# A change to a kernel

A Trainium2 kernel in raw Bass for eight cores. Each change is traced through the code before it is run; then its result is given, and at the end why.

## The inputs

From the reference program:

~~~python
kernel_name = 'mk_prb_d1_jaxref_1024_48b3e3'
def setup_inputs(seed: int = 0):
    np.random.seed(seed)
    _w = jnp.asarray
    def _L0_attn_setup():
        import jax, jax.numpy as jnp
        import numpy as np
        B, L, D, N = (2, 2048, 1024, 16)
        H = D // N
        THETA = 10000.0
        def apply_rope(x):
            l, h = (x.shape[-2], x.shape[-1])
            freqs = THETA ** (-jnp.arange(0, h, 2, dtype=jnp.float32) / h)
            ang = jnp.arange(l, dtype=jnp.float32)[:, None] * freqs
            cos, sin = (jnp.cos(ang), jnp.sin(ang))
            x_even = x[..., 0::2]
            x_odd = x[..., 1::2]
            out_even = cos * x_even - sin * x_odd
            out_odd = sin * x_even + cos * x_odd
            return jnp.stack((out_even, out_odd), axis=-1).reshape(x.shape)
        key = jax.random.key(seed)
        ks = jax.random.split(key, 9)
        s = 0.02
        return {'x': jax.random.normal(ks[0], (B, L, D), dtype=jnp.float32), 'Wq': jax.random.normal(ks[1], (D, D), dtype=jnp.float32) * s, 'bq': jax.random.normal(ks[2], (D,), dtype=jnp.float32) * s, 'Wk': jax.random.normal(ks[3], (D, D), dtype=jnp.float32) * s, 'bk': jax.random.normal(ks[4], (D,), dtype=jnp.float32) * s, 'Wv': jax.random.normal(ks[5], (D, D), dtype=jnp.float32) * s, 'bv': jax.random.normal(ks[6], (D,), dtype=jnp.float32) * s, 'Wo': jax.random.normal(ks[7], (D, D), dtype=jnp.float32) * s, 'bo': jax.random.normal(ks[8], (D,), dtype=jnp.float32) * s, 'scale': jnp.ones((1,), dtype=jnp.float32) * H ** (-0.5)}
    _L0_attn_in = _L0_attn_setup()
    def _L0_ffn_setup():
        import jax, jax.numpy as jnp
        import numpy as np
        THRESHOLD = 0.1
        key = jax.random.key(seed)
        k1, k2, k3 = jax.random.split(key, 3)
        B, S, D, E = (4, 4096, 1024, 8)
        inputs = jax.random.normal(k1, (B, S, D), dtype=jnp.float32)
        gate_w = jax.random.normal(k2, (D, E), dtype=jnp.float32) * 0.02
        gate_b = jnp.zeros((E,), dtype=jnp.float32)
        expert_w = jax.random.normal(k3, (E, D, D), dtype=jnp.float32) * 0.02
        expert_b = jnp.zeros((E, D), dtype=jnp.float32)
        return {'inputs': inputs, 'gate_w': gate_w, 'gate_b': gate_b, 'expert_w': expert_w, 'expert_b': expert_b}
    _L0_ffn_in = _L0_ffn_setup()
    _d = {
        "L0_attn_x": _L0_attn_in["x"],
        "L0_attn_Wq": _L0_attn_in["Wq"],
        "L0_attn_bq": _L0_attn_in["bq"],
        "L0_attn_Wk": _L0_attn_in["Wk"],
        "L0_attn_bk": _L0_attn_in["bk"],
        "L0_attn_Wv": _L0_attn_in["Wv"],
        "L0_attn_bv": _L0_attn_in["bv"],
        "L0_attn_Wo": _L0_attn_in["Wo"],
        "L0_attn_bo": _L0_attn_in["bo"],
        "L0_attn_scale": _L0_attn_in["scale"],
        "L0_ffn_gate_w": _L0_ffn_in["gate_w"],
        "L0_ffn_gate_b": _L0_ffn_in["gate_b"],
        "L0_ffn_expert_w": _L0_ffn_in["expert_w"],
        "L0_ffn_expert_b": _L0_ffn_in["expert_b"],
    }
    _x0 = _d["L0_attn_x"]
    _d["L0_attn_x"] = jax.random.normal(jax.random.fold_in(jax.random.key(seed), 1), (16, 2048, 1024), dtype=_x0.dtype)
    del _x0
    return _d
~~~

## The kernel

This version passes the check below. Parts that the changes do not touch are left out, as marked.

~~~python
import numpy as np
from contextlib import ExitStack
import concourse.bass as bass
import concourse.mybir as mybir
from concourse.bass_utils import run_bass_kernel_spmd
F32 = mybir.dt.float32
BF16 = mybir.dt.bfloat16
AF = mybir.ActivationFunctionType
ALU = mybir.AluOpType
AX = mybir.AxisListType
BC = 2
L = 2048
DM = 1024
NH = 16
HD = 64
NP = 8
NWIN = 4
NT = 16
NFC = 8
NQ = 4
NSLOT = 160
NBETWEEN = 10
LAG_V = 1
NFIRST = 4
LAG_T = 2
LAG_W = 9
WIN0 = (0, 2, 6, 12)
def moment_slot(m):
    return m // 20 if m % 20 == 16 else None
def slot_list():
    return [(dc, win, ds) for dc in range(NP) for win in range(NWIN) for ds in range(2 * win + 2)]
def tail_steps(s):
    out = [("moe", p // 8, p % 8, tt) for p in range(NBETWEEN, 15) for tt in range(NT)]
    lag = LAG_W if s == 0 else NT
    for k in range(NT + lag):
        if k < NT:
            out.append(("moe", 1, 7, k))
        if s == 0 and 0 <= k - LAG_T < NT:
            out.append(("ln", 0, 0, k - LAG_T))
        if k == 5 and s == 0:
            out.append(("bv", 1, 0, 0))
        if 0 <= k - lag < NT:
            out.append(("wo", 1, 8, k - lag))
    if s == 0:
        for tt in range(NT):
            out.append(("v0", 0, 0, tt))
        out.append(("bv", 0, 0, 0))
    for tt in range(NT):
        out.append(("wo", 0, 8, tt))
    return out
def group_numbers():
    num = {}
    for s in range(BC):
        for p in range(NBETWEEN):
            for tt in range(NT):
                num[(s, p // 8, p % 8, tt)] = len(num)
        for kind, icol, e, tt in tail_steps(s):
            if kind in ("moe", "wo"):
                num[(s, icol, e, tt)] = len(num)
    return num
def build_program():
    nc = bass.Bass("TRN2", target_bir_lowering=False, detect_race_conditions=False,
                   dynamic_dma_scratch_size=8192)
    def din(name, shape):
        return nc.dram_tensor(name, list(shape), F32, kind="ExternalInput").ap()
    x_d = din("x", (BC, L, DM))
    wqk_d = din("wqk", (4, 128, 4096))
    wv_d = din("wv", (2, 128, NFC * 512))
    wex_d = din("wex", (9, 2, 128, NFC * 512))
    gw_d = din("gw", (128, 64))
    bqk_d = din("bqk", (128, 16))
    bvz_d = din("bvz", (128, NFC * 9))
    ebx_d = din("ebx", (128, DM))
    gb_d = din("gb", (128, 128))
    ct_d = din("ct", (128, L))
    st_d = din("stb", (128, L))
    tri_d = din("tri", (128, 256))
    idn_d = din("idn", (128, 128))
    e32_d = din("e32", (128, 32))
    eye_d = din("eye", (32, 4))
    scl_d = din("scl", (128, 1))
    out_d = nc.dram_tensor("out", [BC, L, DM], F32, kind="ExternalOutput").ap()
    part_d = nc.dram_tensor("part", [BC, L, 512], F32, kind="Internal").ap()
    rec_d = nc.dram_tensor("rec", [BC * NP, 2 * L], BF16, kind="Internal").ap()
    es = ExitStack()
    def sb(name, shape, dt):
        return es.enter_context(nc.sbuf_tensor("s_" + name, list(shape), dt))
    def sem(name):
        return es.enter_context(nc.semaphore(name))
    xnT = sb("xnT", (128, NFC * L), BF16)
    qo = sb("qo", (128, NP * L), BF16)
    kT = sb("kT", (128, NP * L), BF16)
    kTf = kT[:, :].bitcast(F32)
    qof = qo[:, :].bitcast(F32)
    vh = sb("vh", (128, NT * DM), BF16)
    vhf = vh[:, :].bitcast(F32)
    R1 = sb("R1", (128, 8192), F32)
    Ct = R1[:, 0:2048]
    St = R1[:, 2048:4096]
    tc = [R1[:, 4096 + i * 512: 4608 + i * 512] for i in range(4)]
    wvf = R1[:, 4096:8192]
    stg = R1[:, 6144:8192].bitcast(BF16)
    W = [sb("w0", (128, 4096), BF16), sb("w1", (128, 4096), BF16)]
    Z = sb("Z", (128, 8192), BF16)
    SM = Z[:, 6144:8192].bitcast(F32)
    XS = sb("XS", (128, 2048), F32)
    sqb = XS[:, :].bitcast(BF16)
    rb = sqb[:, 2048:4096]
    XT = sb("XT", (128, 2048), BF16)
    XTf = XT[:, :].bitcast(F32)
    ta = [(tc[0], tc[1]), (XTf[:, 0:512], XTf[:, 512:1024])]
    lg = XTf[:, 0:128]
    ge = XTf[:, 128:256]
    gw1 = XTf[:, 256:384]
    idb = sb("idb", (128, 128), BF16)
    tri = sb("tri", (128, 256), BF16)
    gws = sb("gws", (128, 64), BF16)
    e32 = sb("e32", (128, 32), BF16)
    bvz = sb("bvz", (128, NFC * 9), BF16)
    ones = sb("ones", (32, 128), BF16)
    one32 = sb("one32", (128, 32), BF16)
    ebx = sb("ebx", (128, DM), BF16)
    aug = sb("aug", (128, L), BF16)
    bqk = sb("bqk", (128, 16), F32)
    gbt = sb("gbt", (128, 128), F32)
    eye = sb("eye", (32, 4), F32)
    scl = sb("scl", (128, 1), F32)
    st12 = sb("st12", (128, 24), F32)
    mvar = sb("mvar", (128, 2 * NT), F32)
    lr1 = sb("lr1", (128, NT), F32)
    lr2 = sb("lr2", (128, NT), F32)
    warm = sb("warm", (128, 1), F32)
    rstd = sb("rstd", (128, NT), F32)
    nmr = sb("nmr", (128, NT), F32)
    stat = sb("stat", (64, 16), F32)
    sthi = sb("sthi", (32, 16), F32)
    stm = sb("stm", (32, 8), F32)
    stp = sb("stp", (32, 4), F32)
    dg = sb("dg", (32, 16), BF16)
    negm = sb("negm", (128, 16), F32)
    g16 = sb("g16", (128, 16), F32)
    g16r = sb("g16r", (128, 16), F32)
    wcol = sb("wcol", (128, 128), F32)
    wbf = sb("wbf", (128, 128), BF16)
    RS = sb("RS", (128, 128), F32)
    RT = sb("RT", (128, 32), F32)
    RR = sb("RR", (128, 32), BF16)
    P = [es.enter_context(nc.psum_tensor("P%d" % i, [128, 512], F32)) for i in range(8)]
    OP, SP = P[6], P[7]
    AI = AF.Identity
    GN = group_numbers()
    SLOTS = slot_list()
    def pt(m, kp, h):
        o = ((m % 3) * 4 + kp * 2 + h) * 512
        return Z[:, o:o + 512]
    def x_tile(s, tt):
        if s == 0:
            src = kTf if tt < 8 else qof
            return src[:, (tt % 8) * 1024:(tt % 8 + 1) * 1024]
        if tt == 0:
            return XS[:, 0:1024]
        src = kTf if tt <= NP else vhf
        return src[:, (tt - 1) % NP * 1024:((tt - 1) % NP + 1) * 1024]
    def done_in(m):
        return range(m - 1, m + 1) if m % 2 else range(0)
    s_id = sem("id")
    s_gw = sem("gw_")
    s_cb = sem("cb")
    s_cf = sem("cf")
    s_ms = sem("ms")
    s_wf = [sem("wf%d" % i) for i in range(4)]
    s_wc = sem("wc")
    s_wv = [sem("wv0"), sem("wv1")]
    s_w = [sem("wl0"), sem("wl1")]
    s_cs = sem("cs")
    s_x = [sem("x%d" % i) for i in range(NT)]
    s_bn = sem("bn")
    s_ag = sem("ag")
    s_ep = sem("ep")
    s_va = sem("va")
    s_rs = sem("rs")
    s_nm = sem("nm")
    s_xn = sem("xn")
    s_tp = sem("tp")
    s_xt = sem("xt")
    s_vp = sem("vp")
    s_ve = sem("ve")
    s_gl = sem("gl")
    s_pe = sem("pe")
    s_po = sem("po")
    s_t1 = sem("t1")
    s_t2 = sem("t2")
    s_t3 = sem("t3")
    s_t4 = sem("t4")
    s_re = sem("re")
    s_ro = sem("ro")
    s_sq = sem("sq")
    s_mv = [sem("mv0"), sem("mv1")]
    s_sp = sem("sp_")
    s_sr = sem("sr")
    s_scl = sem("scl_")
    s_m1 = sem("m1")
    s_m2 = sem("m2")
    s_m3 = sem("m3")
    s_m4 = sem("m4")
    s_rt = sem("rt")
    s_dg = sem("dg_")
    s_nb = sem("nb")
    s_ng = sem("ng")
    s_g = sem("g_")
    s_gx = sem("gx")
    s_wb = sem("wb")
    s_wt = sem("wt")
    s_wa = sem("wa")
    s_sc = sem("sc")
    s_ex = sem("ex")
    s_mk = sem("mk")
    s_av = sem("av")
    s_ob = sem("ob")
    s_sm = sem("sm")
    s_sd = [sem("sd0"), sem("sd1")]
    s_ra = sem("ra")
    s_rr = sem("rr")
    s_rd = sem("rd")
    s_rb = sem("rb_")
    s_on = sem("on")
    s_mo = sem("mo")
    s_hf = sem("hf")
    s_ac = sem("ac")
    s_ax = [sem("ax%d" % i) for i in range(4)]
    s_ps = [sem("ps0"), sem("ps1")]
    s_pl = [sem("pl%d" % i) for i in range(4)]
    s_bz = sem("bz")
    s_eb = sem("eb")
    s_o1 = sem("o1")
    s_o0 = sem("o0")
    def half_no(s, t, qd, half):
        return ((s * 2 + t) * NQ + qd) * 2 + half
    def item_no(s, t, qd, win):
        return ((s * 2 + t) * NQ + qd) * NWIN + win
    def load_no(s, kind, icol, e):
        if kind == "qk":
            return s * 22 + e
        return s * 22 + (4 + icol * 8 + e if e < 8 else 21 - icol)
    def sent_to(w):
        n = w // 4
        return (n * 6 + (2, 0, 6, 0)[w % 4]) if w % 2 == 0 else n * 8 + (0, 4, 0, 8)[w % 4]
    def sum_rows(win):
        return ((0, 0), (0, 1)) if win == 0 else ((0, 0), (0, 1), (1, 0), (1, 1))
    def win_no(s, dc, win):
        return (s * NP + dc) * NWIN + win
    def tensor_program(t):
        def transposes(s, tt):
            n = s * NT + tt
            t.wait_ge(s_xn, n + 1)
            if n >= 2:
                t.wait_ge(s_xt, n - 1)
            bank = P[2 + tt % 2][:, :].bitcast(BF16)
            for fc in range(NFC):
                mm = t.transpose(bank[:, fc * 128:(fc + 1) * 128],
                                 XT[:, (tt % 2) * 1024 + fc * 128:(tt % 2) * 1024 + (fc + 1) * 128],
                                 idb[:, :])
            mm.then_inc(s_tp, 1)
        def v_group(s, half, tt):
            g = s * 32 + half * NT + tt
            if g >= 2:
                t.wait_ge(s_ve, g - 1)
            if tt == 0:
                if g > 0:
                    t.wait_ge(s_wv[half], 16 * (s + half))
                if half == 1:
                    t.wait_ge(s_ve, g)
            bank = P[4 + tt % 2]
            for fc in range(NFC):
                if g == 0:
                    t.wait_ge(s_wc, fc + 1)
                mm = t.matmul(bank[:, 0:512], xnT[:, fc * L + tt * 128: fc * L + (tt + 1) * 128],
                              Z[:, half * 4096 + fc * 512: half * 4096 + fc * 512 + 512],
                              start=(fc == 0), stop=(fc == NFC - 1))
            mm.then_inc(s_vp, 1)
        def gate(s, tt):
            if s > 0 and tt == 0:
                t.wait_ge(s_ob, win_no(s, 0, 0))
                t.wait_ge(s_sm, win_no(s, 0, 0))
            for fc in range(NFC):
                mm = t.matmul(P[7][:, tt * 8:(tt + 1) * 8],
                              xnT[:, fc * L + tt * 128: fc * L + (tt + 1) * 128],
                              gws[:, fc * 8:(fc + 1) * 8], start=(fc == 0), stop=(fc == NFC - 1))
            if tt == NT - 1:
                mm.then_inc(s_gl, 1)
        def stats(h):
            t.wait_ge(s_sq, h + 1)
            if h > 0:
                t.wait_ge(s_sr, h)
            o = (h % 2) * 2048
            for eo in range(2):
                for w2 in range(2):
                    mm = t.matmul(P[6][32 * w2:32 * w2 + 32, 0:512], e32[:, :],
                                  sqb[:, o + eo * 1024 + w2 * 512: o + eo * 1024 + w2 * 512 + 512],
                                  start=(eo == 0), stop=(eo == 1))
            mm.then_inc(s_sp, 1)
        def wait_weights(ld):
            t.wait_ge(s_w[ld % 2], 16 * (ld // 2 + 1))
        def group(s, icol, e, tt):
            g = GN[(s, icol, e, tt)]
            bank = P[g % 2]
            if tt == 0:
                wait_weights(load_no(s, "ex", icol, e))
            if g >= 2:
                t.wait_ge(s_ac, g - 1)
            wsl = W[load_no(s, "ex", icol, e) % 2]
            src = xnT if e < 8 else qo
            if e == 8:
                t.wait_ge(s_wa, 2 * (s + 1))
                t.wait_ge(s_eb, 2 - icol)
                t.matmul(bank[:, 0:512], aug[:, tt * 128:(tt + 1) * 128],
                         ebx[:, icol * 512:(icol + 1) * 512], start=True, stop=False)
                if icol == 1 and tt == 0:
                    t.wait_ge(s_on, NP * (s + 1))
            for fc in range(NFC):
                mm = t.matmul(bank[:, 0:512], src[:, fc * L + tt * 128: fc * L + (tt + 1) * 128],
                              wsl[:, fc * 512:(fc + 1) * 512],
                              start=(fc == 0 and e < 8), stop=(fc == NFC - 1))
                if fc == NFC - 1:
                    mm.then_inc(s_mo, 1)
                yield
        def two_groups(s, j):
            p, ta = 2 * j // NT, 2 * j % NT
            icol, e = p // 8, p % 8
            ld = load_no(s, "ex", icol, e)
            g = GN[(s, icol, e, ta)]
            if ta == 0:
                wait_weights(ld)
            if g >= 2:
                t.wait_ge(s_ac, g)
            def part(tt, fc, lo, start):
                return t.matmul(P[tt % 2][:, 0:512],
                                xnT[lo:lo + 64, fc * L + tt * 128: fc * L + (tt + 1) * 128],
                                W[ld % 2][lo:lo + 64, fc * 512:(fc + 1) * 512],
                                start=start and fc == 0, stop=not start and fc == NFC - 1)
            for fc in range(NFC):
                part(ta, fc, 0, True)
                mb = part(ta + 1, fc, 64, True)
                if fc == NFC - 1:
                    mb.then_inc(s_hf, 1)
                yield
            t.wait_ge(s_hf, s * NSLOT // 2 + j + 1)
            for fc in range(NFC):
                ma = part(ta, fc, 64, False)
                mb = part(ta + 1, fc, 0, False)
                if fc == NFC - 1:
                    ma.then_inc(s_mo, 1)
                    mb.then_inc(s_mo, 1)
                yield
        def scores(s, m, kp):
            dc, win, ds = SLOTS[m]
            mg = s * NSLOT + m
            kc = ds * 2 + kp
            off = max(0, (kc - 4 * win) * 128)
            if mg > 0:
                t.wait_ge(s_ex, 2 * (mg - 1) + kp + 1)
            for h in range(2):
                mm = t.matmul(P[2 + kp * 2 + h][:, off:512],
                              kT[h * 64:h * 64 + 64, dc * L + kc * 128: dc * L + (kc + 1) * 128],
                              qo[h * 64:h * 64 + 64, dc * L + win * 512 + off: dc * L + (win + 1) * 512],
                              start=True, stop=True)
            mm.then_inc(s_sc, 1)
        def values(s, m):
            dc, win, ds = SLOTS[m]
            mg = s * NSLOT + m
            if ds == 0 and win_no(s, dc, win) > 0:
                t.wait_ge(s_ob, win_no(s, dc, win))
                t.wait_ge(s_sm, win_no(s, dc, win))
            for kp in range(2):
                kc = ds * 2 + kp
                off = max(0, (kc - 4 * win) * 128)
                t.wait_ge(s_ex, 2 * mg + kp + 1)
                if kc >= 4 * win:
                    t.wait_ge(s_mk, win_no(s, dc, win) * 4 + kc - 4 * win + 1)
                vb = kc * DM + dc * 128
                for q in range(4):
                    t.matmul(OP[q * 32:q * 32 + 32, off:512], vh[:, vb + q * 32:vb + q * 32 + 32],
                             pt(m, kp, q // 2)[:, off:512], start=kc == 0, stop=kc == 4 * win + 3)
            for kp in range(2):
                kc = ds * 2 + kp
                off = max(0, (kc - 4 * win) * 128)
                for h in range(2):
                    r = h * 32 if win == 0 else kp * 64 + h * 32
                    mm = t.matmul(SP[r:r + 32, off:512], one32[:, :], pt(m, kp, h)[:, off:512],
                                  start=ds == 0 and (kp == 0 or win > 0),
                                  stop=ds == 2 * win + 1 and (kp == 1 or win > 0))
            last = ds == 2 * win + 1
            if last:
                mm.then_inc(s_av, 1)
        t.wait_ge(s_id, 16)
        for s in range(BC):
            if s == 0:
                for k in range(NT + LAG_V):
                    if k < NT:
                        transposes(0, k)
                    if k == LAG_V:
                        t.wait_ge(s_gw, 16)
                    if k >= LAG_V:
                        t.wait_ge(s_xt, k - LAG_V + 1)
                        v_group(0, 0, k - LAG_V)
                        gate(0, k - LAG_V)
                t.wait_ge(s_cb, 16 * 4)
                t.wait_ge(s_ms, 2)
            for tq in range(2):
                for qd in range(NQ):
                    ld = load_no(s, "qk", 0, tq * 2 + qd // 2)
                    if qd % 2 == 0:
                        wait_weights(ld)
                    for win in range(NWIN):
                        it = item_no(s, tq, qd, win)
                        b = (it % 2) * 2
                        if it >= 2:
                            t.wait_ge(s_t4, it - 1)
                        if s > 0 and tq == 0 and qd == 0:
                            t.wait_ge(s_ac, GN[(s - 1, 0, 8, NT - 1)] + 1)
                        for eo in range(2):
                            wo = ((qd % 2) * 2 + eo) * 1024
                            for fc in range(NFC):
                                mm = t.matmul(P[b + eo][:, 0:512],
                                              W[ld % 2][:, wo + fc * 128: wo + (fc + 1) * 128],
                                              xnT[:, fc * L + win * 512: fc * L + (win + 1) * 512],
                                              start=(fc == 0), stop=(fc == NFC - 1))
                            mm.then_inc(s_po if eo else s_pe, 1)
                        if win % 2 == 1:
                            h = half_no(s, tq, qd, win // 2)
                            if h > s * 16:
# ... lines 432 to 474 left out
            for kind, icol, e, tt in tail_steps(s):
# ... lines 476 to 482 left out
                elif kind == "v0":
                    t.wait_ge(s_xt, (s + 1) * NT + tt + 1)
                    v_group(s + 1, 0, tt)
                    gate(s + 1, tt)
                else:
                    wait_weights(load_no(s, "ex", icol, 8))
                    if icol == 1:
                        t.wait_ge(s_ob, win_no(s + 1, 0, 0))
                        t.wait_ge(s_sm, win_no(s + 1, 0, 0))
                    else:
                        t.wait_ge(s_eb, 1)
                    for fc in range(NFC):
# ... lines 495 to 498 left out
    def vector_program(v):
        def stats_of(s, tt, half):
            o = (tt % 2) * 12 + half * 6
            return v.bn_stats(st12[:, o:o + 6], x_tile(s, tt)[:, half * 512:(half + 1) * 512])
        def mean_of(s, tt):
            o = (tt % 2) * 12
            v.wait_ge(s_bn, s * NT + tt + 1)
            v.bn_aggr(mvar[:, tt * 2:tt * 2 + 2], st12[:, o:o + 12]).then_inc(s_ag, 1)
        def add_eps(s, tt):
            v.wait_ge(s_ag, s * NT + tt + 1)
            v.tensor_scalar(lr1[:, tt:tt + 1], mvar[:, tt * 2 + 1:tt * 2 + 2], 1e-5, None,
                            op0=ALU.add).then_inc(s_ep, 1)
        def invert(s, tt):
            v.wait_ge(s_ep, s * NT + tt + 1)
            v.reciprocal(lr2[:, tt:tt + 1], lr1[:, tt:tt + 1]).then_inc(s_va, 1)
        def moments(s, tt):
            v.wait_ge(s_x[tt], 16 * (s + 1))
            if s > 0 and tt == 0:
                v.wait_ge(s_nm, NT * s)
                v.wait_ge(s_rs, NT * s)
                v.wait_ge(s_xn, NT * s)
            stats_of(s, tt, 0)
            stats_of(s, tt, 1).then_inc(s_bn, 1)
            mean_of(s, tt)
            add_eps(s, tt)
            invert(s, tt)
        def shift(s, tt):
            v.wait_ge(s_rs, s * NT + tt + 1)
            v.tensor_scalar(nmr[:, tt:tt + 1], mvar[:, tt * 2:tt * 2 + 1], rstd[:, tt:tt + 1], -1.0,
                            op0=ALU.mult, op1=ALU.mult).then_inc(s_nm, 1)
        def v_out(s, half, tt):
            v.wait_ge(s_vp, s * 32 + half * NT + tt + 1)
            o = tt * DM + half * 512
            v.tensor_copy(vh[:, o:o + 512], P[4 + tt % 2][:, 0:512]).then_inc(s_ve, 1)
        def stat_max(h):
            tq = h // 8 % 2
            col = tq * 8 + h % 8
            v.wait_ge(s_sp, h + 1)
            if h >= 16:
                v.wait_ge(s_m2, h // 16)
            v.reduce_max(stat[:, col:col + 1], P[6][0:64, 0:512], axis=AX.X).then_inc(s_sr, 1)
        def evict(s, icol, e, tt):
            g = GN[(s, icol, e, tt)]
            a = R1[:, tt * 512:(tt + 1) * 512]
            bank = P[g % 2]
            v.wait_ge(s_mo, g + 1)
# ... lines 545 to 547 left out
            elif e < 8 or icol == 1:
                v.wait_ge(s_ac, GN[(s, icol, e - 1, tt)] + 1)
            else:
                a = kTf[:, tt * 512:(tt + 1) * 512]
                if tt % 4 == 0:
                    v.wait_ge(s_pl[tt // 4], 64 * (s + 1))
            if e < 8:
                v.scalar_tensor_tensor(a, bank[:, 0:512], wcol[:, tt * 8 + e: tt * 8 + e + 1], a,
                                       op0=ALU.mult, op1=ALU.add).then_inc(s_ac, 1)
            else:
                v.tensor_tensor(a, a, bank[:, 0:512], op=ALU.add).then_inc(s_ac, 1)
        def sums(s, dc, win):
            w = win_no(s, dc, win)
            o = (w % 2) * 512
            v.wait_ge(s_av, w + 1)
            if w >= 2:
                v.wait_ge(s_sd[w % 2], 16 * sent_to(w - 2))
            n = 64 if win == 0 else 128
            v.tensor_copy(SM[0:n, o:o + 512], SP[0:n, 0:512]).then_inc(s_sm, 1)
        def recip(s, dc):
            w = win_no(s, dc, 3)
            p = s * NP + dc
            v.wait_ge(s_sd[0], 16 * sent_to(w - 1))
            v.wait_ge(s_sd[1], 16 * sent_to(w))
            c = (p % 2) * 64
            v.tensor_tensor(RT[:, :], RS[:, c:c + 32], RS[:, c + 32:c + 64], op=ALU.add).then_inc(s_ra, 1)
            v.wait_ge(s_ra, p + 1)
            if p > 0:
                v.wait_ge(s_rd, 16 * p)
            with nc.allow_low_precision(reason="reciprocal in f32 internally, one rounding"):
                v.reciprocal(RR[:, :], RT[:, :]).then_inc(s_rr, 1)
        def scale_out(s, dc):
            p = s * NP + dc
            v.wait_ge(s_rb, 32 * (p + 1))
            v.wait_ge(s_ob, win_no(s, dc, 3) + 1)
            o = qo[:, dc * L:(dc + 1) * L]
            v.tensor_tensor(o, o, rb, op=ALU.mult).then_inc(s_on, 1)
        def scale_part(s, dc, half):
            if half == 0:
                v.wait_ge(s_rb, 32 * (s * NP + dc + 1))
                v.wait_ge(s_ob, win_no(s, dc, 3) + 1)
            o = qo[:, dc * L + half * 1024:dc * L + (half + 1) * 1024]
            mm = v.tensor_tensor(o, o, rb[:, half * 1024:(half + 1) * 1024], op=ALU.mult)
            if half == 1:
                mm.then_inc(s_on, 1)
        def mask(s, m, kp):
            dc, win, ds = SLOTS[m]
            kc = ds * 2 + kp
            if kc >= 4 * win:
                off = (kc - 4 * win) * 128
                v.wait_ge(s_ex, 2 * (s * NSLOT + m) + kp + 1)
                o = ((m % 3) * 4 + kp * 2) * 512
                blk = Z[:, o:o + 1024].rearrange("p (h c) -> p h c", h=2)[:, :, off:off + 128]
                v.tensor_tensor(blk, blk, tri[:, :].rearrange("p (h c) -> p h c", h=2),
                                op=ALU.mult).then_inc(s_mk, 1)
# ... lines 603 to 606 left out
        for s in range(BC):
            if s == 0:
                for i in range(NT + LAG_V + 3):
                    j = i - 1 if i > NFIRST else NT
                    if i < NT:
                        v.wait_ge(s_x[i], 16)
# ... lines 613 to 634 left out
            for tq in range(2):
                for qd in range(NQ):
                    bE = bqk[:, tq * 8 + qd * 2: tq * 8 + qd * 2 + 1]
                    bO = bqk[:, tq * 8 + qd * 2 + 1: tq * 8 + qd * 2 + 2]
                    for win in range(NWIN):
                        it = item_no(s, tq, qd, win)
                        E, O = P[(it % 2) * 2], P[(it % 2) * 2 + 1]
# ... lines 642 to 756 left out
    def scalar_program(sc):
        def root(s, tt):
            sc.wait_ge(s_va, s * NT + tt + 1)
            sc.activation(rstd[:, tt:tt + 1], lr2[:, tt:tt + 1], AF.Sqrt).then_inc(s_rs, 1)
        def normalise(s, tt):
            n = s * NT + tt
            b = tt % 2
            sc.wait_ge(s_nm, n + 1)
            if n >= 2:
                sc.wait_ge(s_tp, n - 1)
            sc.activation(XT[:, b * 1024:(b + 1) * 1024], x_tile(s, tt), AI,
                          bias=nmr[:, tt:tt + 1], scale=rstd[:, tt:tt + 1]).then_inc(s_xn, 1)
        def spread(s, tt):
            n = s * NT + tt
            sc.wait_ge(s_tp, n + 1)
            if s > 0:
                sc.wait_ge(s_mo, GN[(s - 1, 1, 7, tt)] + 1)
            sc.activation(xnT[:, :].rearrange("p (f l) -> p f l", f=NFC)[:, :, tt * 128:(tt + 1) * 128],
                          P[2 + tt % 2][:, :].bitcast(BF16).rearrange("p (f l) -> p f l", f=NFC),
                          AI).then_inc(s_xt, 1)
        def v_out(s, half, tt):
            sc.wait_ge(s_vp, s * 32 + half * NT + tt + 1)
            o = tt * DM + half * 512
            sc.activation(vh[:, o:o + 512], P[4 + tt % 2][:, 0:512], AI).then_inc(s_ve, 1)
        def scale_tables(s, win):
            sc.wait_ge(s_cf, 16 * 4)
            sc.wait_ge(s_t4, item_no(s, 0, NQ - 1, win) + 1)
            both = R1[:, 0:4096].rearrange("p (a l) -> p a l", a=2)[:, :, win * 512:(win + 1) * 512]
            sc.activation(both, both, AI, scale=scl[:, 0:1]).then_inc(s_scl, 1)
        def square(h):
            o = (h % 2) * 2048
            sc.wait_ge(s_ro, 2 * h + 2)
            if h >= 2:
                sc.wait_ge(s_sp, h - 1)
            if h == 16:
                sc.wait_ge(s_on, NP)
            sc.activation(sqb[:, o:o + 1024], stg[:, o:o + 1024], AF.Square)
            sc.activation(sqb[:, o + 1024:o + 2048], stg[:, o + 1024:o + 2048],
                          AF.Square).then_inc(s_sq, 1)
        def out_rows(s, dc, win):
            w = win_no(s, dc, win)
            sl = slice(dc * L + win * 512, dc * L + (win + 1) * 512)
            sc.wait_ge(s_av, w + 1)
            sc.activation(qo[:, sl], OP[:, 0:512], AI).then_inc(s_ob, 1)
# ... lines 801 to 807 left out
                    if NFIRST <= k < NT - 1:
                        root(0, k + 1)
                    if k < NT:
                        normalise(0, k)
                    if k >= 1:
                        spread(0, k - 1)
            for h in range(s * 16, s * 16 + 15):
                square(h)
                if h % 16 in (6, 7):
                    scale_tables(s, h % 2 * 2)
                    scale_tables(s, h % 2 * 2 + 1)
            for tt in range(NT):
                v_out(s, 1, tt)
                if tt == 1:
                    square(s * 16 + 15)
                if tt == 7:
                    sc.wait_ge(s_m4, s + 1)
                    sc.activation(stp[:, :], stp[:, :], AF.Sqrt).then_inc(s_rt, 1)
                if tt == 9:
                    sc.wait_ge(s_g, 8 * s + 3)
                    sc.activation(ge, lg, AF.Exp).then_inc(s_gx, 1)
            sc.wait_ge(s_ng, s + 1)
            for m in range(NSLOT):
                dc, win, ds = SLOTS[m]
                mg = s * NSLOT + m
                for kp in range(2):
                    off = max(0, (ds * 2 + kp - 4 * win) * 128)
                    sc.wait_ge(s_sc, 2 * mg + kp + 1)
                    for h in range(2):
                        c = dc * 2 + h
                        a = sc.activation(pt(m, kp, h)[:, off:512], P[2 + kp * 2 + h][:, off:512],
                                          AF.Exp, bias=negm[:, c:c + 1])
                    a.then_inc(s_ex, 1)
                if ds == 0 and m > 0:
                    pd, pw, _ = SLOTS[m - 1]
                    out_rows(s, pd, pw)
            out_rows(s, NP - 1, NWIN - 1)
            if s == 0:
                sc.wait_ge(s_va, 2 * NT)
                sc.activation(rstd[:, :], lr2[:, :], AF.Sqrt).then_inc(s_rs, NT)
                for k in range(NT + 1):
                    if k < NT:
                        normalise(1, k)
                    if k >= 1:
                        spread(1, k - 1)
                for tt in range(NT):
                    v_out(1, 0, tt)
    def pool_program(g):
        def load(ld, src):
            g.dma_start(out=W[ld % 2][:, :], in_=src).then_inc(s_w[ld % 2], 16)
        def load_expert(s, icol, e):
            load(load_no(s, "ex", icol, e), wex_d[e, icol])
        def load_v(half):
            g.dma_start(out=Z[:, half * 4096:(half + 1) * 4096], in_=wv_d[half]).then_inc(s_wv[half], 16)
        g.dma_start(out=idb[:, :], in_=idn_d).then_inc(s_id, 16)
        g.dma_start(out=gws[:, :], in_=gw_d).then_inc(s_gw, 16)
        for fc in range(NFC):
            if fc % 2 == 0:
                g.wait_ge(s_wf[fc // 2], 16)
            g.tensor_copy(Z[:, fc * 512:(fc + 1) * 512], wvf[:, fc * 512:(fc + 1) * 512]).then_inc(s_wc, 1)
        g.wait_ge(s_xn, 9)
        load(0, wqk_d[0])
        g.wait_ge(s_xn, 13)
        for dst, src in ((tri, tri_d), (e32, e32_d), (bvz, bvz_d), (ebx, ebx_d)):
            g.dma_start(out=dst[:, :], in_=src).then_inc(s_cb, 16)
        load(1, wqk_d[1])
        load_v(1)
        for s in range(BC):
            for tq in range(2):
                for qd in range(NQ):
                    for win in range(NWIN):
                        it = item_no(s, tq, qd, win)
                        h = half_no(s, tq, qd, win // 2)
                        so = (h % 2) * 2048 + (win % 2) * 512
                        g.wait_ge(s_t2, it + 1)
                        if h >= 2 and win % 2 == 0:
                            g.wait_ge(s_mv[h % 2], 16 * 8 * (h // 2))
                            g.wait_ge(s_sq, h - 1)
                        g.tensor_tensor(stg[:, so:so + 512], ta[it % 2][0], ta[it % 2][1],
                                        op=ALU.subtract).then_inc(s_re, 1)
                        g.wait_ge(s_t4, it + 1)
                        g.tensor_tensor(stg[:, so + 1024:so + 1536], tc[2], tc[3],
                                        op=ALU.add).then_inc(s_ro, 1)
                    if qd % 2 == 1:
                        g.wait_ge(s_po, item_no(s, tq, qd, NWIN - 1) + 1)
                        if tq == 0:
                            load(load_no(s, "qk", 0, 2 + qd // 2), wqk_d[2 + qd // 2])
                        else:
                            load_expert(s, 0, qd // 2)
            for m in range(NSLOT):
                for k in done_in(m):
                    if k % NT == NT - 1:
                        p = k // NT
                        g.wait_ge(s_mo, GN[(s, p // 8, p % 8, NT - 1)] + 1)
                        load_expert(s, (p + 2) // 8, (p + 2) % 8)
            for p in range(NBETWEEN, 16):
                if p == 13 and s == 0:
                    g.wait_ge(s_av, win_no(s, NP - 1, NWIN - 1) + 1)
                    load_v(0)
                    g.wait_ge(s_on, NP)
                    load_v(1)
                g.wait_ge(s_mo, GN[(s, p // 8, p % 8, NT - 1)] + 1)
                if p + 2 < 16:
                    load_expert(s, (p + 2) // 8, (p + 2) % 8)
                else:
                    load_expert(s, 15 - p, 8)
            if s == 0:
                g.wait_ge(s_mo, GN[(s, 1, 8, NT - 1)] + 1)
                load(22, wqk_d[0])
                g.wait_ge(s_mo, GN[(s, 0, 8, NT - 1)] + 1)
                load(23, wqk_d[1])
    def sync_program(y):
        def x_load(s, tt):
            y.dma_start(out=x_tile(s, tt),
                        in_=x_d[s, tt * 128:(tt + 1) * 128, :]).then_inc(s_x[tt], 16)
        def tables():
            y.dma_start(out=Ct, in_=ct_d).then_inc(s_cs, 16)
            y.dma_start(out=St, in_=st_d).then_inc(s_cs, 16)
        def acc_load(s, icol, tt):
            y.dma_start(out=R1[:, tt * 512:(tt + 1) * 512],
                        in_=x_d[s, tt * 128:(tt + 1) * 128,
                                icol * 512:(icol + 1) * 512]).then_inc(s_ax[tt // 4], 16)
        def send_sums(s, dc, win):
            w = win_no(s, dc, win)
            p = s * NP + dc
            o = (w % 2) * 512
            y.wait_ge(s_sm, w + 1)
            if w >= 8 and win == 0:
                y.wait_ge(s_rr, p - 1)
            for kp, h in sum_rows(win):
                c = (p % 2) * 64 + kp * 32 + h * 16 + win * 4
                r = kp * 64 + h * 32
                y.dma_start(out=RS[:, c:c + 4],
                            in_=SM[r:r + 1, o:o + 512].rearrange("o (p j) -> o p j", j=4)
                            ).then_inc(s_sd[w % 2], 16)
        def send_recip(s, dc):
            p = s * NP + dc
            y.wait_ge(s_rr, p + 1)
            y.dma_start(out=rec_d[p].rearrange("(c p j) -> p c j", c=8, j=4),
                        in_=RR[:, :].rearrange("p (c j) -> p c j", j=4)).then_inc(s_rd, 16)
        def spread_recip(s, dc):
            p = s * NP + dc
            y.wait_ge(s_rd, 16 * (p + 1))
            if p > 0:
                y.wait_ge(s_on, p)
            for h in range(2):
                y.dma_start(out=rb[h * 64:h * 64 + 64, :],
                            in_=rec_d[p:p + 1, h * L:(h + 1) * L].to_broadcast([64, L])
                            ).then_inc(s_rb, 16)
        for tt in range(NT):
            x_load(0, tt)
            if tt == 2:
                for i in range(4):
                    y.dma_start(out=wvf[:, i * 1024:(i + 1) * 1024],
                                in_=wv_d[0, :, i * 1024:(i + 1) * 1024]).then_inc(s_wf[i], 16)
        for dst, src in ((bqk, bqk_d), (gbt, gb_d), (eye, eye_d), (scl, scl_d)):
            y.dma_start(out=dst[:, :], in_=src).then_inc(s_cf, 16)
        tables()
        y.wait_ge(s_xn, NT)
        for s in range(BC):
            for tq in range(2):
                dst = qo if tq else kT
                for qd in range(NQ):
                    for half in range(2):
                        h = half_no(s, tq, qd, half)
                        y.wait_ge(s_ro, 2 * h + 2)
                        so = (h % 2) * 2048
                        for hh in range(4):
                            dc = qd * 2 + hh // 2
                            for eo in range(2):
                                r = (hh % 2) * 64 + eo * 32
                                y.dma_start(
                                    out=dst[r:r + 32, dc * L + half * 1024: dc * L + half * 1024 + 1024],
                                    in_=stg[hh * 32:hh * 32 + 32, so + eo * 1024: so + eo * 1024 + 1024]
                                ).then_inc(s_mv[h % 2], 16)
            y.wait_ge(s_mv[0], 16 * 8 * 8 * (s + 1))
            y.wait_ge(s_mv[1], 16 * 8 * 8 * (s + 1))
            y.wait_ge(s_sq, 16 * (s + 1))
            for tt in range(NT):
                acc_load(s, 0, tt)
            y.wait_ge(s_sp, 16 * (s + 1))
            if s == 0:
                x_load(1, 0)
            order = [(icol, e, tt) for icol in range(2) for e in range(8) for tt in range(NT)]
            for m in range(NSLOT):
                dc, win, ds = SLOTS[m]
                if ds == 0 and m > 0:
                    pd, pw, _ = SLOTS[m - 1]
                    send_sums(s, pd, pw)
                if dc > 0:
                    if WIN0[win] + ds == 0 and s == 0:
                        y.wait_ge(s_sc, 2 * m)
                        x_load(1, dc)
                    if WIN0[win] + ds == 7:
                        send_recip(s, dc - 1)
                    if WIN0[win] + ds == 9:
                        spread_recip(s, dc - 1)
                if m >= 2:
                    for k in done_in(m - 2):
                        icol, e, tt = order[k]
                        back = tt - 2 if (icol, e) == (0, 7) else tt + 14 if (icol, e) == (1, 0) else NT
                        if 0 <= back < NT:
                            y.wait_ge(s_ps[back % 2], 16 * (s * 8 + back // 2 + 1))
                            acc_load(s, 1, back)
                        if (icol, e) == (0, 7):
                            y.wait_ge(s_ac, GN[(s, 0, 7, tt)] + 1)
                            y.dma_start(out=part_d[s, tt * 128:(tt + 1) * 128, :],
                                        in_=R1[:, tt * 512:(tt + 1) * 512]).then_inc(s_ps[tt % 2], 16)
            y.wait_ge(s_sc, 2 * NSLOT * (s + 1))
            if s == 0:
                x_load(1, 8)
            send_sums(s, NP - 1, NWIN - 1)
            send_recip(s, NP - 1)
            spread_recip(s, NP - 1)
            def part_load(tt):
                y.dma_start(out=kTf[:, tt * 512:(tt + 1) * 512],
                            in_=part_d[s, tt * 128:(tt + 1) * 128, :]).then_inc(s_pl[tt // 4], 16)
            if s == 0:
                y.wait_ge(s_av, win_no(s, NP - 1, NWIN - 1) + 1)
                for tt in range(9, NT):
                    x_load(1, tt)
                y.wait_ge(s_xn, NT + NP + 1)
            for tt in range(NT):
                part_load(tt)
            for kind, icol, e, tt in tail_steps(s):
                if kind == "v0" and tt == 0:
                    y.wait_ge(s_o1, 16 * NT)
                    tables()
                elif kind == "wo":
                    y.wait_ge(s_ac, GN[(s, icol, 8, tt)] + 1)
                    src = R1 if icol else kTf
                    y.dma_start(out=out_d[s, tt * 128:(tt + 1) * 128, icol * 512:(icol + 1) * 512],
                                in_=src[:, tt * 512:(tt + 1) * 512]).then_inc(s_o1 if icol else s_o0, 16)
            y.wait_ge(s_o0, 16 * NT * (s + 1))
        y.wait_ge(s_o1, 16 * NT * BC)
    with nc.Block() as block:
        block.tensor(tensor_program)
        block.vector(vector_program)
        block.scalar(scalar_program)
        block.gpsimd(pool_program)
        block.sync(sync_program)
    es.close()
    return nc
def _host_inputs(L0_attn_Wq, L0_attn_bq, L0_attn_Wk, L0_attn_bk, L0_attn_Wv,
                 L0_attn_bv, L0_attn_Wo, L0_attn_bo, L0_attn_scale,
                 L0_ffn_gate_w, L0_ffn_gate_b, L0_ffn_expert_w, L0_ffn_expert_b):
    f32 = np.float32
    Wq, Wk, Wv, Wo = (np.asarray(a, f32) for a in (L0_attn_Wq, L0_attn_Wk, L0_attn_Wv, L0_attn_Wo))
    bq, bk, bv, bo = (np.asarray(a, f32) for a in (L0_attn_bq, L0_attn_bk, L0_attn_bv, L0_attn_bo))
    scale = np.asarray(L0_attn_scale, f32)
    gw = np.asarray(L0_ffn_gate_w, f32)
    gb = np.asarray(L0_ffn_gate_b, f32)
    ew = np.asarray(L0_ffn_expert_w, f32)
    eb = np.asarray(L0_ffn_expert_b, f32)
    def rows(qd, eo):
        return np.concatenate([(4 * qd + h) * HD + 2 * np.arange(32) + eo for h in range(4)])
    ins = {}
    wqk = np.zeros((4, 128, 4096), f32)
    bqk = np.zeros((128, 16), f32)
    for tq, (w, b) in enumerate(((Wk, bk), (Wq, bq))):
        for qd in range(NQ):
            for eo in range(2):
                idx = rows(qd, eo)
                img = w[idx].T.reshape(NFC, 128, 128).transpose(1, 0, 2).reshape(128, 1024)
                o = ((qd % 2) * 2 + eo) * 1024
                wqk[tq * 2 + qd // 2, :, o:o + 1024] = img
                bqk[:, tq * 8 + qd * 2 + eo] = b[idx]
    ins["wqk"] = wqk
    ins["bqk"] = bqk
    ins["wv"] = np.ascontiguousarray(Wv.T.reshape(NFC, 128, 2, 512).transpose(2, 1, 0, 3).reshape(2, 128, NFC * 512))
    wex = np.zeros((9, 2, 128, NFC * 512), f32)
    for e in range(9):
        m = ew[e] if e < 8 else Wo.T
        wex[e] = m.reshape(8, 128, 2, 512).transpose(2, 1, 0, 3).reshape(2, 128, NFC * 512)
    ins["wex"] = wex
    ins["gw"] = np.ascontiguousarray(gw.reshape(8, 128, 8).transpose(1, 0, 2).reshape(128, 64))
    bvz = np.zeros((128, NFC, 9), f32)
    bvz[:, :, 8] = bv.reshape(NFC, 128).T
    ins["bvz"] = bvz.reshape(128, NFC * 9)
    ebx = np.zeros((128, DM), f32)
    ebx[0:8] = eb
    ebx[8] = bo
    ins["ebx"] = ebx
    ins["gb"] = np.tile(gb.reshape(1, 8), (128, 16))
    ins["scl"] = np.repeat(scale.reshape(1, 1), 128, axis=0)
    freqs = 10000.0 ** (-np.arange(0, HD, 2, dtype=np.float64) / HD)
    ang = np.arange(L, dtype=np.float64)[:, None] * freqs[None, :]
    ins["ct"] = np.ascontiguousarray(np.tile(np.cos(ang).astype(f32).T, (4, 1)))
    ins["stb"] = np.ascontiguousarray(np.tile(np.sin(ang).astype(f32).T, (4, 1)))
    k_i = np.arange(128)
    tri = np.where(k_i[None, :] < k_i[:, None], f32(0.0), f32(1.0))
    ins["tri"] = np.concatenate([tri, tri], axis=1)
    ins["idn"] = np.eye(128, dtype=f32)
    ins["e32"] = np.where(k_i[:, None] // 32 == np.arange(32)[None, :], f32(1.0), f32(0.0))
    ins["eye"] = np.ascontiguousarray(np.eye(32, dtype=f32)[:, 0:4])
    return ins
def kernel(L0_attn_x, L0_attn_Wq, L0_attn_bq, L0_attn_Wk, L0_attn_bk,
           L0_attn_Wv, L0_attn_bv, L0_attn_Wo, L0_attn_bo, L0_attn_scale,
           L0_ffn_gate_w, L0_ffn_gate_b, L0_ffn_expert_w, L0_ffn_expert_b):
    x = np.ascontiguousarray(np.asarray(L0_attn_x, np.float32))
    shared = _host_inputs(L0_attn_Wq, L0_attn_bq, L0_attn_Wk, L0_attn_bk,
                          L0_attn_Wv, L0_attn_bv, L0_attn_Wo, L0_attn_bo,
                          L0_attn_scale, L0_ffn_gate_w, L0_ffn_gate_b,
                          L0_ffn_expert_w, L0_ffn_expert_b)
    nc = build_program()
    in_maps = []
    for c in range(8):
        m = dict(shared)
        m["x"] = x[2 * c:2 * c + 2]
        in_maps.append(m)
    res = run_bass_kernel_spmd(nc, in_maps, core_ids=list(range(8)))
    out = np.concatenate([res.results[c]["out"] for c in range(8)], axis=0)
    return out
~~~

## The check

Each version is built for the chip and then run in the instruction-level simulator with its race detector on. The run must end, and the outputs must be finite and agree with the reference within bounds. A version can fail by a data race, a semaphore race, a deadlock, NaN or inf, wrong values, a read of memory that it has not written, or a refusal by the build. The simulator fills memory that was never written with NaN and refuses most reads of bytes that still belong to an earlier tile.

## Change 1, to the kernel above

~~~diff
--- before.py
+++ after.py
@@ -228,7 +228,7 @@
     s_hf = sem("hf")
     s_ac = sem("ac")
     s_ax = [sem("ax%d" % i) for i in range(4)]
-    s_ps = [sem("ps0"), sem("ps1")]
+    s_ps = [sem("ps%d" % i) for i in range(8)]
     s_pl = [sem("pl%d" % i) for i in range(4)]
     s_bz = sem("bz")
     s_eb = sem("eb")
@@ -1005,14 +1005,14 @@
                 if m >= 2:
                     for k in done_in(m - 2):
                         icol, e, tt = order[k]
-                        back = tt - 2 if (icol, e) == (0, 7) else tt + 14 if (icol, e) == (1, 0) else NT
+                        back = tt - 8 if (icol, e) == (0, 7) else tt + 8 if (icol, e) == (1, 0) else NT
                         if 0 <= back < NT:
-                            y.wait_ge(s_ps[back % 2], 16 * (s * 8 + back // 2 + 1))
+                            y.wait_ge(s_ps[back % 8], 16 * (s * 2 + back // 8 + 1))
                             acc_load(s, 1, back)
                         if (icol, e) == (0, 7):
                             y.wait_ge(s_ac, GN[(s, 0, 7, tt)] + 1)
                             y.dma_start(out=part_d[s, tt * 128:(tt + 1) * 128, :],
-                                        in_=R1[:, tt * 512:(tt + 1) * 512]).then_inc(s_ps[tt % 2], 16)
+                                        in_=R1[:, tt * 512:(tt + 1) * 512]).then_inc(s_ps[tt % 8], 16)
             y.wait_ge(s_sc, 2 * NSLOT * (s + 1))
             if s == 0:
                 x_load(1, 8)
~~~

### Trace

1. The hunks, in order.
 - Hunk 1: `s_ps` grows from two semaphores to eight, `ps0` to `ps7`.
 - Hunk 2: in `sync_program`, `back` becomes `tt - 8` for (0, 7) and `tt + 8` for (1, 0). The wait goes to `s_ps[back % 8]` with value `16 * (s * 2 + back // 8 + 1)`. The store of R1 to `part_d` increments `s_ps[tt % 8]`. Buffers touched: R1 and `part_d`.

2. Semaphore budget. Six more are declared. Scalar names from `s_id` to `s_o0`, counted along the list: id, gw, cb, cf, ms, wc, cs, bn, ag, ep, va, rs, nm, xn, tp, xt, vp, ve, gl, pe, po, t1-t4, re, ro, sq, sp, sr, scl, m1-m4, rt, dg, nb, ng, g, gx, wb, wt, wa, sc, ex, mk, av, ob, sm, ra, rr, rd, rb, on, mo, hf, ac, bz, eb, o1, o0, 62. Lists: wf 4, wv 2, w 2, x 16, mv 2, sd 2, ax 4, pl 4, ps 8, that is 44. 106 in all, against the 256 on the core in the Trainium skill's overview, of which some are reserved. Room remains.

3. Does every `back` from 0 to 15 occur once? In (0, 7), `tt` = 8..15 gives 0..7, and smaller `tt` gives negatives, skipped. In (1, 0), `tt` = 0..7 gives 8..15, and `tt` = 8..15 gives 16..23, skipped. So there are sixteen `acc_load(s, 1, back)` calls, each once, in rising order.

4. Is each store issued before its reload's wait? Positions in `order`: (0, 7, tt) is 112 + tt, (1, 0, tt) is 128 + tt. Reload 0 is at k = 120, after store 0 at k = 112; at k = 120 the reload comes before store 8. Reload 7 is at k = 127, before store 15. Reload 8 is at k = 128, after store 8 at k = 120. Reload 15 is at k = 135. Every store is eight positions earlier.

5. Wait values. On `s_ps[0]`, s = 0: store 0 brings 16, store 8 brings 32. Reload 0 waits for 16 * (0 + 0 + 1) = 16, and reload 8 for 32. For s = 1: reload 0 waits for 48, reload 8 for 64; stores bring the same. Middle trip: `back` = 5, s = 1 waits on `s_ps[5]` for 48, its third store. Last: `back` = 15 on `s_ps[7]`, 64.

6. Could two DMAs in flight fill one count together? The Trainium skill's DMA page warns that engine completions of a later DMA can fill an earlier wait. Store 8 on `s_ps[0]` is issued at k = 120 after sync has passed the wait for 16 from store 0 in the same trip, since the reload stands first in the body. Store 0 of s = 1 follows reload 8's wait for 32. So each semaphore has one outstanding store at a time. That also makes the race rule clean: no wait is met by mixed increments.

7. The reload overwrites R1 slice `back` that the store reads. `s_ps` reaching its full count closes that, since the store has finished. Vector's accumulation for (0, 7) finished by `s_ac` before the store.

8. Does vector's eviction of (1, 0) see the reload? Its lines are partly left out in `evict`. The increments go to `s_ax[tt // 4]`, four loads per semaphore: s = 0, first pass 64, second 128. Reloads still rise in order and the first-column loads all precede them; the semaphore totals are unchanged. Only full group counts are safe with unordered completions; the printed change does not alter which loads belong to which group.

9. Could later reloads deadlock? Evictions of (1, 0, tt) must be reachable. `done_in(m)` yields m-1, m for odd m, so k = 120, 121 are handled at m - 2 = 121, m = 123. Reload 3, last of the first group, has k = 123, m = 125. Group (1, 0, 0) is k = 128, finished around slot 129. The group for tt 4..7 ends at k = 127, m = 129; needed for k = 132 near slot 133. Group 8..11 ends at k = 131, m = 133; needed at k = 136, slot 137. Group 12..15 ends at k = 135, m = 137; needed at k = 140.

10. Can sync block before issuing them? Up to m = 133 the `s_ac` waits are for groups up to k = 127 only, and `send_sums` waits for sums of the preceding window. At reload 8..15 no `s_ac` wait occurs. `send_sums` at m = 140 (dc = 7 begins) follows all reloads at m = 137. Within dc = 6 (slots 120 to 139), window starts are m = 120, 122, 126, 132; `send_sums` at 132 needs window 2's sums, slots 126 to 131. Would vector, in order, block before that on an eviction lacking its load? Evictions by slot 131 reach k = 131, (1, 0, 3), whose loads came at m = 125. Reply and mask work need nothing later. `send_recip` at WIN0 + ds = 7 is m = 133, needing `recip` of dc 5, whose sums were sent by m = 120.

11. The `x_load(1, 6)` at m = 120 waits for `s_sc` 240, unrelated. Old schedule: reload 15 at k = 129; the new one is six positions later, still five ahead of k = 143.

12. Final users: `part_load` reads `part_d` rows after stores. All stores were covered by the sixteen waits on `s_ps`, so DRAM reads follow landed writes.

13. Forecast: a pass. The riskiest access is `acc_load` over R1 slice `back`, closed by `y.wait_ge(s_ps[back % 8], ...)` with one outstanding store per semaphore; the residual risk lies in the elided eviction wait and vector slot order.

Verdict before the run: it passes the check (chance of passing: 91 in 100).

### Result

The version passed the check. It also gave the right result on a Trainium2 chip.

## Why change 1 passed

A near version failed with a semaphore race:

~~~text
SemaphoreRace: SP (I-24257) waits for semaphore $190 ps0 >= 16, which can be met by SP (I-24231) (incremented it to 16) and also by SP (I-24250) (incremented it to 64): on hardware the wait may pass after either.
~~~

From that version to this one:

~~~diff
--- before.py
+++ after.py
@@ -229,5 +229,5 @@
     s_ac = sem("ac")
     s_ax = [sem("ax%d" % i) for i in range(4)]
-    s_ps = [sem("ps0"), sem("ps1")]
+    s_ps = [sem("ps%d" % i) for i in range(8)]
     s_pl = [sem("pl%d" % i) for i in range(4)]
     s_bz = sem("bz")
@@ -1008,10 +1008,10 @@
                         back = tt - 8 if (icol, e) == (0, 7) else tt + 8 if (icol, e) == (1, 0) else NT
                         if 0 <= back < NT:
-                            y.wait_ge(s_ps[back % 2], 16 * (s * 8 + back // 2 + 1))
+                            y.wait_ge(s_ps[back % 8], 16 * (s * 2 + back // 8 + 1))
                             acc_load(s, 1, back)
                         if (icol, e) == (0, 7):
                             y.wait_ge(s_ac, GN[(s, 0, 7, tt)] + 1)
                             y.dma_start(out=part_d[s, tt * 128:(tt + 1) * 128, :],
-                                        in_=R1[:, tt * 512:(tt + 1) * 512]).then_inc(s_ps[tt % 2], 16)
+                                        in_=R1[:, tt * 512:(tt + 1) * 512]).then_inc(s_ps[tt % 8], 16)
             y.wait_ge(s_sc, 2 * NSLOT * (s + 1))
             if s == 0:
~~~

The place that could break is the reuse of one semaphore by several `part_d` stores in flight. The stores now run eight tiles ahead of their reloads: at (0, 7, 8) the reload of tile 0 comes first in the loop body, after stores 0 to 7 have been issued.

With `s_ps[tt % 2]`, stores 0, 2, 4 and 6 all increment `ps0` before the first wait on it. The message shows this: the wait `ps0 >= 16` can be met by the increment to 16 and also by the one to 64, which is the fourth store. The rule is in the message and in the DMA skill page: stores on one queue are not ordered at completion, and their engine increments can fill each other's count, so each slot in flight that is waited for on its own needs its own semaphore.

With `s_ps[tt % 8]`, store 8 shares a semaphore with store 0 only, within one sequence. It is issued after `y.wait_ge(s_ps[back % 8], 16 * (s * 2 + back // 8 + 1))` has passed for tile 0, because the reload stands before the store in the body. Store 0 of the second sequence follows reload 8 of the first, which waits for 32. So each semaphore has one store in flight, and the values 16, 32, 48, 64 each have one source.

The trace in hindsight. Step 6 decided it: "each semaphore has one outstanding store at a time". The near version's message bears that out.

The numbers of step 9 hold on recount: `done_in(129)` yields 128 and 129, reload 3 is issued at m = 125, and the group of tiles 4 to 7 ends at k = 127, m = 129.

Step 10 is false in "`send_recip` at WIN0 + ds = 7 is m = 133". `WIN0[win] + ds` is the slot's place within its dc, so for dc = 6 the value 7 falls at m = 127. The sums of dc 5 are still sent at m = 120, so the step's conclusion stands.

Step 11 is false in "still five ahead of k = 143". Reload 15 is at k = 135, which is eight positions ahead of k = 143; five is the distance to k = 140, where step 9 has the last group of loads needed.

Steps 8 to 10 rest on the left-out lines of `evict` and of the vector loop; the pass settles that doubt for the simulator, and the chip run gave the right result.

To carry over. When a change lets more DMAs be in flight before the first wait on them, count the increments each semaphore can receive before each wait, and check that each one the wait does not count is ordered after those it counts.
